# A change to a kernel

A Trainium2 kernel in raw Bass. Each change is traced through the code before it is run; then its result is given, and at the end why.

## The inputs

From the reference program:

~~~python
kernel_name = 'mk_flamingo_gated_d1_seqx_r4_3bbf6c'
~~~

The reference program's inputs, by name, type and shape:

~~~text
x: float32 [16, 256, 256]
ctx_1024: float32 [16, 256, 256]
g_xattn: float32 [1]
g_ffn: float32 [1]
L0_xattn_Wq: float32 [256, 256]
L0_xattn_bq: float32 [256]
L0_xattn_Wk: float32 [256, 256]
L0_xattn_bk: float32 [256]
L0_xattn_Wv: float32 [256, 256]
L0_xattn_bv: float32 [256]
L0_xattn_Wo: float32 [256, 256]
L0_xattn_bo: float32 [256]
L0_ffn_w_router: float32 [256, 8]
L0_ffn_w1: float32 [8, 256, 512]
L0_ffn_w3: float32 [8, 256, 512]
L0_ffn_w2: float32 [8, 512, 256]
L0_ffn_ws1: float32 [256, 512]
L0_ffn_ws3: float32 [256, 512]
L0_ffn_ws2: float32 [512, 256]
~~~

## The kernel

This version passes the check below. Parts that the changes do not touch are left out, as marked.

~~~python
from contextlib import ExitStack
import numpy as np
import concourse.bass as bass
from concourse import mybir
F32 = mybir.dt.float32
F32R = mybir.dt.float32r
I32 = mybir.dt.int32
U32 = mybir.dt.uint32
ALU = mybir.AluOpType
ACT = mybir.ActivationFunctionType
AX = mybir.AxisListType.X
P = 128
NB, L, E = 16, 256, 256
H, D = 16, 16
NX, HID = 8, 512
TC = L // P
# ... lines 17 to 19 left out
R = 3
RV = 4
RX = 7
RC = 2
AHEAD = 4
# ... lines 25 to 45 left out
LAST_X = NB - AHEAD
# ... lines 47 to 83 left out
def moved(e, sem, value):
    if isinstance(value, int) and value <= 0:
        return
    e.wait_ge(sem, value)
class Batch:
    def __init__(self, b):
        self.b = b
        self.slot = b % R
        self.turn = b // R
        self.v_slot = b % RV
        self.x_slot = b % RX
        self.c_slot = b % RC
    def n(self, per=1, k=0):
        return self.b * per + k
def build(nc, x, ctxT, gates, wT, bqk, bv, bo, wr, wall, cst, out):
    with ExitStack() as keep:
        def sem(name):
            return keep.enter_context(nc.semaphore(name))
        def sb(stack, name, shape, dt=F32):
            return stack.enter_context(nc.sbuf_tensor(name, shape, dt))
        qk_d = nc.dram_tensor("qk_d", (R, 8, P, L), F32, kind="Internal").ap()
# ... lines 105 to 114 left out
        counters = sb(keep, "counters", [P, 2, P], F32R)
# ... lines 116 to 123 left out
        with ExitStack() as a:
            wt_h = sb(a, "wt_h", [P, 3, EC, E], F32R)
            wt_l = sb(a, "wt_l", [P, 3, EC, E], F32R)
            bqk_s = sb(a, "bqk_s", [P, 4])
            bv_s = sb(a, "bv_s", [P, EC, P])
            c_s = sb(a, "c_s", [P, EC, L])
            xn_s = sb(a, "xn_s", [P, TC, E])
            xnT_h = sb(a, "xnT_h", [P, EC, L], F32R)
            xnT_l = sb(a, "xnT_l", [P, EC, L], F32R)
            c_h = [sb(a, f"c_h{i}", [P, EC, L], F32R) for i in range(RC)]
            c_l = [sb(a, f"c_l{i}", [P, EC, L], F32R) for i in range(RC)]
            qk_s = sb(a, "qk_s", [P, 8, L], F32R)
            q4 = [sb(a, f"q4_{i}", [P, H // 2, L], F32R) for i in range(R)]
            k4 = [sb(a, f"k4_{i}", [P, H // 2, L], F32R) for i in range(R)]
            x_s = [sb(a, f"x_{i}", [P, TC, E]) for i in range(RX)]
            v_s = [sb(a, f"v_{i}", [P, TC, H, PVW]) for i in range(RV)]
# ... lines 140 to 145 stand in the diff
            wo_h = sb(a, "wo_h", [P, EC, E], F32R)
            wo_l = sb(a, "wo_l", [P, EC, E], F32R)
            gbo = sb(a, "gated_bo", [P, E])
            wr_s = sb(a, "wr_s", [P, EC, NX])
            bst2 = sb(a, "bn_st2", [P, TC, 6])
            bmv2 = sb(a, "bn_mv2", [P, TC, 2])
            rstd2 = sb(a, "rstd2", [P, TC])
            mean2 = sb(a, "minus_mean2", [P, TC])
            shift2 = sb(a, "shift2", [P, TC])
            pT = sb(a, "probs_T", [P, 8, TC * L])
            wt_raw = pT[:, 0:4, :]
            oT_s = [sb(a, f"oT_{i}", [P, 4, L]) for i in range(2)]
            rsum = sb(a, "rsum", [P, TC, H])
            o_s = sb(a, "o_s", [P, TC, E])
# ... lines 160 to 162 left out
            xn2_s = [sb(a, f"xn2_{i}", [P, TC, XW]) for i in range(R)]
# ... lines 164 to 166 left out
            lgd = [sb(a, f"logits_less_max{i}", [P, TC, NX]) for i in range(R)]
            ex = [sb(a, f"router_exp{i}", [P, TC, NX]) for i in range(R)]
# ... lines 169 to 209 left out
            tabf = sb(m, "tabf", [P, TW])
        fin_h, fin_l = (u[0][:, 0:FC * TR].rearrange("p (f t) -> p f t", f=FC) for u in (w_h, w_l))
        SS = keep.enter_context(nc.psum_tensor("bank_ss", [P, 1024], F32))
        SM = keep.enter_context(nc.psum_tensor("bank_sm", [P, 1024], F32))
        bank = [SS[:, 0:512], SS[:, 512:1024], SM[:, 0:512], SM[:, 512:1024]]
        bank += [keep.enter_context(nc.psum_tensor(f"bank{i}", [P, 512], F32)) for i in range(4, 8)]
        T2, T0, T1 = bank[5], bank[6], bank[7]
        OT = [bank[4][:, 0:L], bank[4][:, L:2 * L]]
        V_RAMP, Q_RAMP = bank[4], T1
        mT_p, lg_p, rk_p = T0[0:H, 0:L], T1[:, 0:TC * NX], T2[:, 0:TC * NX]
        rk_tail = bank[4][:, 0:TC * NX]
        lg_tail = T2[:, TC * NX:2 * TC * NX]
        first_mT = (mT[0:2 * HALF, :], oT_h[0:2 * HALF, 0, :])
        psX, psY, psH1, psH3 = bank[4], bank[5], bank[2:4], bank[0:2]
# ... lines 224 to 230 stand in the diff
        k_ps = sem("k_ps"); kH_ok = sem("k_high_ok"); kh_ok = sem("kh_ok"); kl_ok = sem("kl_ok")
        v_ps = sem("v_ps"); vr_ok = sem("vr_ok");
        high_st = [sem(f"{side}_high_st") for side in "qk"]; low_st = [sem(f"{side}_low_st") for side in "qk"]; stk = [sem(f"stk{i}") for i in range(R)]
        sm_ps = sem("sm_ps"); mx_ok = sem("mx_ok"); mT_ps = sem("mT_ps"); mT_ok = sem("mT_ok")
        mrow = sem("mrow"); first_mrow = sem("first_mrow")
        ss_ps = sem("ss_ps"); exp_ok = sem("exp_ok"); pv_ps = sem("pv_ps"); ot_ok = sem("ot_ok")
        oq_ps = sem("oq_ps"); o_ok = sem("o_ok"); oT_ps = sem("oT_ps"); oTh_ok = sem("oTh_ok")
        oTl_ok = sem("oTl_ok"); op_ps = sem("op_ps"); xb_ok = sem("xb_ok")
        x2_ok = sem("x2_ok"); xn2_ok = sem("xn2_ok"); x2_st = sem("x2_st"); xT_st = sem("xT_st")
        xn2T_ps = sem("xn2T_ps"); xn2T_ok = sem("xn2T_ok"); lg_ps = sem("lg_ps"); lgc_ok = sem("lgc_ok"); pos_ok = sem("pos_ok"); lgd_ok = sem("lgd_ok")
        ex_ok = sem("ex_ok"); oh_ok = sem("oh_ok"); rk_ps = sem("rk_ps"); slot_ok = sem("slot_ok")
        sc_done = [sem(f"sc_done{k}") for k in range(2)]; acc_ok = sem("acc_ok")
        chain = sem("chain")
        cnt_ps = sem("cnt_ps"); tab_ok = sem("tab_ok"); ends_ok = sem("ends_ok"); z_first = sem("z_first"); z_done = sem("z_done");
        w_in = [sem(f"w_in{i}") for i in range(WP)]; w_used = sem("w_used"); w_ok = sem("w_ok")
        xg_in = sem("xg_in"); xs_in = [sem(f"xs_in{i}") for i in range(2)]; xt_ok = sem("xt_ok"); xh_ok = sem("xh_ok"); xl_ok = sem("xl_ok")
        h1_ps = sem("h1_ps"); h3_ps = sem("h3_ps"); sg_ok = sem("sg_ok"); g_ok = sem("g_ok")
        gh_ok = sem("gh_ok"); gl_ok = sem("gl_ok"); w2_ps = sem("w2_ps"); last_up = sem("last_up"); last_sg = sem("last_sg"); last_g = sem("last_g"); last_gh = sem("last_gh"); last_gl = sem("last_gl"); last_w2 = sem("last_w2"); last_mix = sem("last_mix"); last_st = sem("last_st")
        y_ok = sem("y_ok"); y_st = sem("y_st"); to_in = sem("to_in"); go_ok = sem("go_ok"); tok_ok = sem("tok_ok"); x2_in = sem("x2_in")
        yg_in = [sem(f"yg_in{i}") for i in range(NB)]
        spare_ok = sem("spare_ok"); mix_ok = sem("mix_ok"); o_st = [sem(f"o_st{i}") for i in range(2)]
        block = keep.enter_context(nc.Block())
        def iterations(e, one):
            for i in range(-AHEAD, NB):
# ... lines 255 to 257 left out
        def among_first(batch, n):
            return batch.b < n
        def exp_bank(b, pv):
            return SM if b == NB - 1 and pv % 2 or b == NB - 2 and pv == PAIRS - 1 else SS
        def q_bank(A):
            return Q_RAMP if among_first(A, R) else T2
        def max_bank(b, p):
            return SS if b == 0 and p % 2 else SM
# ... lines 266 to 269 left out
        def clear_behind(e, lists, done):
            for k in lists:
                z = e.value_load(tab[0:1, T_Z + k:T_Z + k + 1], min_val=0, max_val=NX * REG - 2 * TR)
                e.dma_start(xs_d[bass.ds(z, 2 * TR), :].rearrange("(t p) d -> p t d", p=P),
                            zero[:, :].unsqueeze(1).to_broadcast([P, 2 * TS, XW])).then_inc(done, 16)
# ... lines 275 to 282 left out
        def _(sp):
            def load_x(n):
                moved(sp, var1_ok, n.n(1, -1))
                sp.dma_start(x_s[n.x_slot][:, :, :], x[bass.ds(n.b, 1)].rearrange("b (t p) d -> p (b t) d", p=P)).then_inc(x_in[n.b % 2], 16)
# ... lines 287 to 308 left out
            def half_out(A, side):
                for high, done, st in ((0, (qH_ok, kH_ok)[side], high_st[side]), (2, (ql_ok, kl_ok)[side], low_st[side])):
                    moved(sp, st, A.n(16))
                    sp.wait_ge(done, A.n(1, 1))
                    c8 = 4 * side + high
                    sp.dma_start(qk_d[A.slot, c8:c8 + 2].rearrange("c p t -> p c t"), qk_s[:, c8:c8 + 2, :].bitcast(F32)).then_inc(st, 16)
            def terms_in(F, side):
                if among_first(F, R):
                    sp.wait_ge((q_zero, k_init)[side][F.b], 1)
                for st, terms, c8 in ((high_st[side], ((1, 2), (0, 1))[side], 4 * side), (low_st[side], ((0,), (2,))[side], 4 * side + 2)):
                    sp.wait_ge(st, F.n(16, 16))
                    rows = qk_d[F.slot, c8:c8 + 2].rearrange("c p t -> (c p) t").rearrange("(s j) t -> j s t", j=2 * D)
                    for term in terms:
                        dst = (q4, k4)[side][F.slot][term:P:GAP, :, :]
                        sp.dma_start(dst.bitcast(F32), rows).then_inc(stk[F.slot], 16)
# ... lines 324 to 328 left out
            def first_rows(half):
                sp.wait_ge(mT_ok, half + 1)
                for par in range(2):
                    row = ROWS * par + MROW
                    sp.dma_start(q4[0][row:row + 1, HALF * half:HALF * half + HALF, :].bitcast(F32),
                                 first_mT[half][par:2 * HALF:2, :].bitcast(F32)).then_inc((first_mrow, mrow)[half], 16)
            def one(i):
                X, Eb, A, F, C, S2, S3 = (stage(i, k) for k in (5, 4, 3, 2, 0, -2, -3))
                if C and C.b > 0:
                    max_rows(C)
                if Eb and Eb.b > R:
                    load_c(Eb)
                if S3:
                    store_turned(S3)
                if F and not among_first(F, R):
                    sp.wait_ge(ss_ps, F.n(PAIRS, -(R - 1) * PAIRS))
                    terms_in(F, 1)
                    terms_in(F, 0)
                if A:
                    half_out(A, 1)
# ... lines 349 to 352 left out
                if A:
                    half_out(A, 0)
# ... lines 355 to 360 left out
                                 xs_d[bass.ds(r, TR), FQ * fg:FQ * (fg + 1)].rearrange("(t p) d -> p t d", p=QD)).then_inc(xg_in, 16)
            def load_shared(j, done=None):
                moved(sp, xl_ok, j - 1 if done is None else done)
                sp.wait_ge(xT_st, min(NB, j + 1) * 16)
                sp.dma_start(xsT[j % 2][:, :, :].rearrange("p c t -> p (c t)"), xT_d[j]).then_inc(xs_in[j % 2], 16)
            def store_turned(b):
                sp.wait_ge(xn2T_ok, b.n(1, 1))
                sp.dma_start(xT_d[b.b], xn2T[:, :, :].rearrange("p c t -> p (c t)")).then_inc(xT_st, 16)
            def store_x2(b):
                sp.wait_ge(x2_ok, b.n(1, 1))
                moved(sp, x2_st, b.n(16))
                sp.dma_start(x2_d[b.b], x2_s[:, :, :].rearrange("p t d -> p (t d)")).then_inc(x2_st, 16)
            b0, b1, b2 = (Batch(k) for k in range(R))
            load_c(b1)
# ... lines 375 to 392 stand in the diff
            terms_in(b2, 0)
            for i in range(NB):
                one(i)
            store_turned(Batch(NB - 3))
            load_shared(2)
            store_x2(Batch(NB - 2))
            store_turned(Batch(NB - 2))
            load_shared(3)
            store_x2(Batch(NB - 1))
            load_shared(4)
            store_turned(Batch(NB - 1))
            load_shared(5)
            sp.wait_ge(ends_ok, 1)
            clear_behind(sp, (0,), z_first)
# ... lines 407 to 422 left out
            def load_rows(u):
                r = tile_row(u)
                moved(sp, y_st, u * 32)
                sp.dma_start(to[:, :].unsqueeze(2), parts(xs_d, r, TR)[:, :, E:XW].bitcast(I32), allow_slow_non_contiguous=True).then_inc(to_in, 16)
# ... lines 427 to 463 left out
        def _(pe):
# ... lines 465 to 472 left out
            def weights(batch, w):
                if among_first(batch, 1):
# ... lines 475 to 484 left out
                pe.wait_ge(xl_ok, g + 1)
                moved(pe, sg_ok, g)
                half_up(p, psH1, 0, h1_ps)
            def up3(g, p):
                moved(pe, g_ok, g)
                half_up(p, psH3, W3O, h3_ps)
            def down(g, p):
                pe.wait_ge(gl_ok, g + 1)
                pe.wait_ge(y_ok, g + 1)
                for t in range(TS):
                    r = three(psY[:, t * E:(t + 1) * E], lambda k: (gT_h[:, k, t * P:(t + 1) * P], gT_l[:, k, t * P:(t + 1) * P]),
                              lambda k: (w_h[p][:, W2O + k * E:W2O + (k + 1) * E],
                                         w_l[p][:, W2O + k * E:W2O + (k + 1) * E]), FC)
                r.then_inc(w2_ps, 1)
# ... lines 499 to 504 stand in the diff
                if pv == (0 if V.b else HALF):
                    pe.wait_ge(mrow, V.n(32, 32))
                moved(pe, exp_ok, V.n(PAIRS, pv - (V.b * PAIRS + pv > (NB - 1) * PAIRS - 2)))
                for par in range(2):
                    for half in range(TC):
                        own = slice(ROWS * par, ROWS * par + ROWS)
                        r = pe.matmul(exp_bank(V.b, pv)[:, par * 512 + half * L:par * 512 + (half + 1) * L],
                                      k4[V.slot][own, pv, half * P:(half + 1) * P], q4[V.slot][own, pv, :],
                                      start=True, stop=True)
                r.then_inc(ss_ps, 1)
            def scores_to_max(B, p):
                if p == 0:
                    pe.wait_ge(stk[B.slot], B.turn * 96 + 96)
                moved(pe, mx_ok, B.n(PAIRS, p - (among_first(B, 1) or B.b == 1 and p == 0)))
                if among_first(B, 1) and p == 1:
# ... lines 520 to 527 left out
            def values(V, g):
                if g == 0:
                    if among_first(V, RV):
                        pe.wait_ge(v_init, V.b + 1)
                    pe.wait_ge(vr_ok, max(R, V.n(1, 1)))
# ... lines 533 to 587 left out
            def logits(S3, at):
                if among_first(S3, 1):
# ... lines 590 to 592 left out
                    for k in range(EC):
                        r = pe.matmul(at[:, t * NX:(t + 1) * NX], xn2T[:, k, t * P:(t + 1) * P],
                                      wr_s[:, k, :], start=k == 0, stop=k == EC - 1)
                r.then_inc(lg_ps, 1)
            def rank(S3, at):
                pe.wait_ge(oh_ok, S3.n(1, 1))
                moved(pe, acc_ok, S3.n())
                if among_first(S3, 1):
                    pe.wait_ge(count_ok, 1)
                upper, ones = counters[:, 0, :], counters[:, 1, :]
                pe.matmul(at, ones, acc[:, :, :].rearrange("p t e -> p (t e)"), start=True, stop=False)
                r = pe.matmul(at, upper, msk[:, :, :].rearrange("p t e -> p (t e)"), start=False, stop=True)
                r.then_inc(rk_ps, 1)
            def one(i):
# ... lines 607 to 616 stand in the diff
                    if B:
                        scores_to_max(B, p)
                    if p == 0 and C and among_first(C, 1):
                        turn_first(1)
                    if p == 0 and C and not among_first(C, 1):
                        turn_max(C, S2)
                    if p == 0 and S3 and by_scalar(S3):
                        turn_norm(S3)
                    if p == 0 and S:
                        values(S, 2)
                    if p == 1 and S3:
                        logits(S3, lg_p)
                    if p == 1 and A:
                        pe.wait_ge(cl_ok, A.n(1, 1))
                        if among_first(A, R):
                            moved(pe, kh_ok, A.n())
                        else:
                            pe.wait_ge(vr_ok, A.n())
                        weights(A, 1)
                        for oc in range(EC):
# ... lines 637 to 642 stand in the diff
                            pe.wait_ge(mT_ok, C.n(1, 2))
                        if S2:
                            pe.wait_ge(oTl_ok, S2.n(1, 1))
                        else:
                            moved(pe, xnTl_ok, A.n())
                        if A.b == 0:
                            pe.wait_ge(k_in, 16)
                        transposes(T0, xn_s, xnT_ps)
                    if p == 3 and A and among_first(A, R):
                        weights(A, 2)
                        moved(pe, vr_ok, A.n())
                        for t in range(TC):
                            project_rows(V_RAMP, t, c_h[A.c_slot], c_l[A.c_slot], wt_h[:, 2], wt_l[:, 2], v_ps)
                    if p == 3 and S2:
# ... lines 657 to 667 left out
                    if p == 5 and S:
# ... lines 669 to 674 left out
                        if among_first(S, 1):
# ... lines 676 to 679 left out
                    if p == 5 and A:
                        pe.wait_ge(xnTl_ok, A.n(1, 1))
                        if among_first(A, R):
# ... lines 683 to 685 left out
                        if S3:
                            pe.wait_ge(pos_ok, S3.n(1, 1))
# ... lines 688 to 694 left out
                    if p == 7 and A and not among_first(A, R):
                        pe.wait_ge(qh_ok, A.n(1, 1))
                        for t in range(TC):
                            project_rows(T2, t, c_h[A.c_slot], c_l[A.c_slot], wt_h[:, 2], wt_l[:, 2], v_ps)
                    if p == 7 and A and A.b == 0:
                        pe.wait_ge(few_in, 64)
                        pe.wait_ge(wt_in[3], 16)
                        for k in range(EC):
                            r = pe.matmul(SS[:, 512:512 + E], bv_s[:, k, :], wt_raw[:, 3, k * E:(k + 1) * E], start=k == 0, stop=k == EC - 1)
# ... lines 704 to 733 left out
            pe.wait_ge(pos_ok, NB - 3)
# ... lines 735 to 742 left out
            for g in range(3, EARLY):
                up1(g, SHARED)
                if g == 3:
                    pe.wait_ge(acc_ok, NB)
                    pe.matmul(T0[:, 0:NX], counters[:, 1, :], acc[:, 0, :], start=True, stop=True).then_inc(cnt_ps, 1)
# ... lines 748 to 795 left out
        def _(act):
# ... lines 797 to 800 left out
            def high_context(Eb):
                act.wait_ge(c_in, Eb.n(16, 16))
                moved(act, v_ps, Eb.n(2, -2 * (RC - 1)))
                act.activation(c_h[Eb.c_slot][:, :, :], c_s[:, :, :], ACT.Copy).then_inc(ch_ok, 1)
            def clear_k(i):
                act.activation(k4[i][:, :, :], K[:, C_MROW:C_MROW + 1].unsqueeze(2).to_broadcast([P, H // 2, L]), ACT.Copy).then_inc(k_init[i], 1)
            def clear_q(i):
                act.activation(q4[i][:, :, :], zero[:, 0:1].unsqueeze(2).to_broadcast([P, H // 2, L]), ACT.Copy).then_inc(q_zero[i], 1)
# ... lines 809 to 812 left out
            def probs(V, pv):
                if pv == 0 and among_first(V, 1):
                    act.wait_ge(wtl_ok, 4)
                    act.wait_ge(bo_ps, 1)
                act.wait_ge(ss_ps, V.n(PAIRS, pv + 1))
                moved(act, pv_ps, V.n(4, pv // 2 - 1))
                act.activation(pT[:, 2 * (pv % 4):2 * (pv % 4) + 2, :].rearrange("p h t -> p (h t)"),
                               exp_bank(V.b, pv)[:, :], ACT.Exp, scale=D ** -0.5).then_inc(exp_ok, 1)
            def head_out(V, g):
                if V:
                    act.wait_ge(pv_ps, V.n(4, g + 1))
                    moved(act, oq_ps, V.n(2, -2))
                    act.activation(oT_s[V.b % 2][:, g, :], OT[g % 2], ACT.Copy).then_inc(ot_ok, 1)
            def from_bank(dst, bnk, ps, b, used, count, done):
                act.wait_ge(ps, b.n(1, 1))
                moved(act, used, count)
                act.activation(dst[:, :, :], bnk[:, :].rearrange("p (c t) -> p c t", c=EC), ACT.Copy).then_inc(done, 1)
            def first_max(half):
                act.wait_ge(mT_ps, half + 1)
# ... lines 832 to 837 stand in the diff
                for t in range(TC):
                    r = act.activation(xn2_s[S2.slot][:, t, 0:E], x2_s[:, t, :], ACT.Identity, bias=shift2[:, t:t + 1], scale=rstd2[:, t:t + 1])
                r.then_inc(xn2_ok, 1)
            def norm_out(S3):
                moved(act, xT_st, S3.n(16))
                from_bank(xn2T, T1, xn2T_ps, S3, lg_ps, S3.n(), xn2T_ok)
            def router_exp(S3):
                act.wait_ge(lgd_ok, S3.n(1, 1))
                act.activation(ex[S3.slot][:, :, :], lgd[S3.slot][:, :, :], ACT.Exp).then_inc(ex_ok, 1)
            def one(i):
                Eb, A, F, C, S, S2, S3 = (stage(i, k) for k in (4, 3, 2, 0, -1, -2, -3))
                def q_or_k(side, bnk, ps, half):
                    if half == 0:
                        act.wait_ge(ps, A.n(2, 2))
# ... lines 852 to 857 left out
                    for oc in range(EC):
                        dst = qk_s[:, 4 * side + 2 * half + oc, :]
                        r = act.activation(dst.bitcast(F32) if half else dst, bnk[:, oc * L:(oc + 1) * L], ACT.Identity,
                                           bias=bqk_s[:, 2 * side + oc:2 * side + oc + 1])
                    r.then_inc(((qH_ok, qh_ok), (kH_ok, kh_ok))[side][half], 1)
                def before(p):
                    if p == 0 and F:
                        act.wait_ge(v_ps, F.n(2, 2))
                        moved(act, pv_ps, F.n(4, -4 * (RV - 1)))
                        act.activation(v_s[F.v_slot][:, :, :, 0:D], (V_RAMP if among_first(F, R) else T2)[:, :].rearrange("p (t h d) -> p t h d", t=TC, h=H),
                                       ACT.Copy).then_inc(vr_ok, 1)
                    if p == 0 and C and among_first(C, 1):
                        first_max(1)
                    if p == 0 and C and not among_first(C, 1):
# ... lines 872 to 874 left out
                        act.activation(mT[:, :], mT_p, ACT.Copy, scale=-1.0).then_inc(mT_ok, 1)
# ... lines 876 to 879 left out
                    if p == 2 and A:
                        q_or_k(1, T2, k_ps, 0)
                    if p == 3:
                        head_out(S, 3)
                    if p == (2 if A and A.b == 0 else 3) and A:
                        from_bank(xnT_h, T0, xnT_ps, A, q_ps, A.n(2), xnTh_ok)
# ... lines 886 to 888 left out
                        q_or_k(0, q_bank(A), q_ps, 0)
                    if p == 7:
                        head_out(C, 1)
                    if p == 7 and S:
                        out_high(S)
                def behind(p):
                    if p == 0 and S3:
                        norm_out(S3)
                    if p == 2 and A:
                        q_or_k(1, T2, k_ps, 1)
                    if p == 4 and Eb:
                        if Eb.b > 0:
                            high_context(Eb)
                        if Eb.b == 2:
# ... lines 903 to 908 stand in the diff
                        norm(S2)
                    if i == SPLIT_AT and p in (1, 3, 5):
                        n = p // 2
                        act.wait_ge(w_in[n], 16)
                        act.activation(w_h0[:, part(n)], wraw[:, part(n)], ACT.Copy).then_inc(w_used, 1)
                    if i == NB - 1 and p == 1:
                        x_high_shared(0, 0)
                for p in range(PAIRS):
                    before(p)
                    V, pv = late_pair(C, S, p)
                    if V:
                        probs(V, pv)
                    behind(p)
                if A and among_first(A, R - 1):
# ... lines 923 to 926 left out
                if A and among_first(A, 1):
                    act.wait_ge(few_in, 64)
                    act.activation(gate[:, :], gt[:, :], ACT.Tanh).then_inc(gate_ok, 1)
                    act.activation(counters[:, :, :].rearrange("p n q -> p (n q)"), K[:, C_UP:C_UP + 2 * P], ACT.Copy).then_inc(count_ok, 1)
# ... lines 931 to 1021 left out
        def _(v):
# ... lines 1023 to 1036 left out
            def clear_q(i):
                v.tensor_copy(q4[i][:, :, :], zero[:, 0:1].unsqueeze(2).to_broadcast([P, H // 2, L])).then_inc(q_zero[i], 1)
            def clear_k(i):
                v.tensor_copy(k4[i][:, :, :], K[:, C_MROW:C_MROW + 1].unsqueeze(2).to_broadcast([P, H // 2, L])).then_inc(k_init[i], 1)
# ... lines 1041 to 1043 left out
            def weights_low(first, count):
                for n, w in list(enumerate(W_ORDER))[first:first + count]:
                    v.wait_ge(wth_ok, n + 1)
                    rest, high = (wt_l[:, w], wt_h[:, w]) if w < 3 else (wo_l[:, :, :], wo_h[:, :, :])
                    v.tensor_tensor(rest, wt_raw[:, w, :].rearrange("p (c n) -> p c n", c=EC), high.bitcast(F32), ALU.subtract).then_inc(wtl_ok, 1)
            def scale_gates():
                v.wait_ge(gate_ok, 1)
                link(v.tensor_scalar(gsc[:, 0:1], gate[:, 1:2], 1.0 / 3.0, None, ALU.mult))
                link(v.tensor_scalar(gsc[:, 1:2], gate[:, 1:2], 2.0 / 3.0, None, ALU.mult))
            def out_bias():
                v.wait_ge(bo_ps, 1)
                v.wait_ge(few_in, 64)
                link(v.tensor_tensor(gbo[:, :], SS[:, 512:512 + E], gbo[:, :], ALU.add))
                v.tensor_scalar(gbo[:, :], gbo[:, :], gate[:, 0:1], None, ALU.mult).then_inc(gbo_ok, 1)
            def bank_chunks(bnk):
                return bnk[:, :].rearrange("p (c t) -> p c t", c=EC)
            v.wait_ge(zero_ok, 1)
            clear_q(0)
            clear_v(0)
            def low(dst, ps, high):
                return v.tensor_tensor(dst, ps, high.bitcast(F32), ALU.subtract)
            def stats(src, st):
                for t in range(TC):
                    r = v.bn_stats(st[:, t, :], src[:, t, :])
                mark(r)
            def mean_and_variance(st, mv):
                settle(apart=True)
                for t in range(TC):
                    r = v.bn_aggr(mv[:, t, :], st[:, t, :])
# ... lines 1073 to 1080 stand in the diff
                if p == 0:
                    moved(v, mT_ps, B.n(1, 2 - R))
                v.tensor_reduce(mx[B.slot][:, :, :].rearrange("p t (q r) -> p r t q", r=2)[:, :, :, p],
                                max_bank(B.b, p)[:, :].rearrange("p (r t k) -> p r t k", r=2, t=TC), AX, ALU.max).then_inc(mx_ok, 1)
            def best_two(S3, at):
                v.wait_ge(lg_ps, S3.n(1, 1))
                for t in range(TC):
                    r = v.max(m8[:, t, :], at[:, t * NX:(t + 1) * NX])
                link(r)
                for t in range(TC):
                    r = v.max_index(top[:, t, :], m8[:, t, :], at[:, t * NX:(t + 1) * NX])
                r.then_inc(lgc_ok, 1)
                moved(v, ex_ok, S3.n(1, 1 - R))
                v.tensor_tensor(lgd[S3.slot][:, :, :], m8[:, :, :], m8[:, :, 0:1].to_broadcast([P, TC, NX]), ALU.subtract).then_inc(lgd_ok, 1)
            def masks(S3):
                v.wait_ge(lgc_ok, S3.n(1, 1))
                link(v.tensor_tensor(oh[:, :, :, :],
                                     K[:, C_TI:C_TI + NX].unsqueeze(1).unsqueeze(1).to_broadcast([P, TC, 2, NX]),
                                     top[:, :, 0:2].unsqueeze(3).to_broadcast([P, TC, 2, NX]), ALU.is_equal))
                link(v.tensor_tensor(msk[:, :, :], oh[:, :, 0, :], oh[:, :, 1, :], ALU.add))
                v.tensor_tensor(acc[:, 1, :], acc[:, 0, :].bitcast(F32), msk[:, 0, :].bitcast(F32), ALU.add).then_inc(oh_ok, 1)
            def positions(S3, at):
                v.wait_ge(rk_ps, S3.n(1, 1))
                v.tensor_tensor(pos[:, :, :], at.rearrange("p (t e) -> p t e", t=TC),
                                K[:, C_EB:C_EB + NX].unsqueeze(1).to_broadcast([P, TC, NX]), ALU.add).then_inc(pos_ok, 1)
            def list_slots(S3):
                v.wait_ge(pos_ok, S3.n(1, 1))
                link(v.tensor_tensor(pr[:, :, :, :], oh[:, :, :, :], pos[:, :, :].unsqueeze(2).to_broadcast([P, TC, 2, NX]), ALU.mult))
# ... lines 1109 to 1116 left out
            def score_weights(S3):
                settle()
                v.scalar_tensor_tensor(wts[:, S3.n(TC):S3.n(TC, TC), :], ex[S3.slot][:, :, 0:2], gsc[:, 1:2],
                                       rec[:, :].unsqueeze(2).to_broadcast([P, TC, 2]), ALU.mult, ALU.mult)
            def residual(S2):
# ... lines 1122 to 1124 left out
                v.scalar_tensor_tensor(x2_s[:, :, :], T1[:, :].rearrange("p (t d) -> p t d", t=TC), gate[:, 0:1],
                                       x_s[S2.x_slot][:, :, :], ALU.mult, ALU.add).then_inc(x2_ok, 1)
# ... lines 1127 to 1129 left out
            def residual_variance(S2):
                mean_and_variance(bst2, bmv2)
                add_eps(bmv2, var2_ok)
            def norm(S2):
                v.wait_ge(rstd2_ok, S2.n(1, 1))
                moved(v, sc_done[1], S2.n(32, 32 - R * 32))
                for t in range(TC):
                    r = v.tensor_scalar(xn2_s[S2.slot][:, t, 0:E], x2_s[:, t, :], bmv2[:, t, 0:1], rstd2[:, t:t + 1], ALU.subtract, ALU.mult)
                r.then_inc(xn2_ok, 1)
            def divide(S):
# ... lines 1140 to 1144 left out
                for qc, bnk in enumerate((T0, T1)):
                    r = v.tensor_tensor(o_s[:, qc, :].rearrange("p (h d) -> p h d", d=D),
                                        bnk[:, :].rearrange("p (h w) -> p h w", w=PVW)[:, :, 0:D],
                                        rsum[:, qc, :].unsqueeze(2).to_broadcast([P, H, D]), ALU.mult)
                r.then_inc(o_ok, 1)
            def out_low(S):
                v.wait_ge(oTh_ok, S.n(1, 1))
                low(oT_l[:, :, :], bank_chunks(T0), oT_h[:, :, :]).then_inc(oTl_ok, 1)
            def one(i):
                Eb, A, B, S, S2, S3, S4 = (stage(i, k) for k in (4, 3, 1, -1, -2, -3, -4))
                def stats_ahead():
                    v.wait_ge(x_in[Eb.b % 2], 16 * (Eb.b // 2) + 16)
                    stats(x_s[Eb.x_slot], bst)
                def variance_ahead():
                    moved(v, xn_ok, Eb.n())
# ... lines 1160 to 1168 stand in the diff
                        residual(S2)
                    if p == 5 and S2:
                        residual_variance(S2)
                    if p == 6 and S:
                        divide(S)
                    if p == 7 and S2 and not by_scalar(S2):
                        norm(S2)
                def behind(p):
                    if p == 0 and Eb and Eb.b != R:
                        stats_ahead()
                    if p == 0 and S4:
                        score_sum(S4)
                        score_weights(S4)
# ... lines 1182 to 1187 stand in the diff
                    if p == 3 and A:
                        v.wait_ge(xnTh_ok, A.n(1, 1))
                        low(xnT_l[:, :, :], bank_chunks(T0), xnT_h[:, :, :]).then_inc(xnTl_ok, 1)
                    if p == 4 and S2:
                        residual_stats(S2)
                    if p == 4 and S3:
                        positions(S3, rk_p)
                    if p == 5 and i == NB - 1:
                        list_slots(S3)
                        score_sum(S3)
                        score_weights(S3)
                    if p == 7 and S:
                        out_low(S)
                    if i == NB - 1 and p in (0, 1, 3):
                        n = (0, 1, None, 2)[p]
                        v.wait_ge(w_used, n + 1)
                        v.tensor_tensor(w_l0[:, part(n)], wraw[:, part(n)], w_h0[:, part(n)].bitcast(F32), ALU.subtract).then_inc(w_ok, 1)
# ... lines 1205 to 1211 left out
                if Eb and Eb.b == 0:
# ... lines 1213 to 1217 left out
                if A and among_first(A, R - 1):
# ... lines 1219 to 1224 left out
                if A and A.b == R:
                    clear_v(R)
# ... lines 1227 to 1237 left out
            def gated(g):
# ... lines 1239 to 1241 left out
                for n in range(2):
                    r = v.tensor_tensor(gg[:, 2 * n:2 * n + 2, :].rearrange("p f t -> p (f t)"),
                                        sg[:, 2 * n:2 * n + 2, :].rearrange("p f t -> p (f t)"), psH3[n][:, :], ALU.mult)
# ... lines 1245 to 1287 left out
            link(v.tensor_tensor(tge[:, :, :], cnt[:, :].unsqueeze(2).to_broadcast([P, NX, NTHR]),
                                 K[:, C_THR:C_THR + NTHR].unsqueeze(1).to_broadcast([P, NX, NTHR]), ALU.is_gt))
# ... lines 1290 to 1292 left out
            link(v.tensor_tensor(tpe[:, :, :], before, ntl[:, :].unsqueeze(1).to_broadcast([P, NX, NX]), ALU.mult))
# ... lines 1294 to 1299 left out
            link(v.tensor_tensor(dlt[:, :], tend[:, :], ntl[:, :], ALU.subtract))
            v.tensor_scalar(tabf[:, T_B:T_B + NX], dlt[:, :], float(EARLY), None, ALU.add)
            link(v.tensor_tensor(tgt[:, :, :], tend[:, :].unsqueeze(1).to_broadcast([P, NR, NX]),
                                 K[:, C_TI:C_TI + NR].unsqueeze(2).to_broadcast([P, NR, NX]), ALU.is_le))
            v.tensor_reduce(te_n[:, :], tgt[:, :, :], AX, ALU.add)
            link(v.tensor_tensor(tpr[:, :, :], tgt[:, :, :], ntl[:, :].unsqueeze(1).to_broadcast([P, NR, NX]), ALU.mult))
            link(v.tensor_reduce(tb_n[:, :], tpr[:, :, :], AX, ALU.add))
            link(v.tensor_scalar(te_n[:, :], te_n[:, :], float(NX - 1), float(REG), ALU.min, ALU.mult))
            link(v.tensor_tensor(tb_n[:, :], K[:, C_TI:C_TI + NR], tb_n[:, :], ALU.subtract))
            link(v.scalar_tensor_tensor(tabf[:, T_ROW:T_ROW + NR], tb_n[:, :], float(TR), te_n[:, :], ALU.mult, ALU.add))
# ... lines 1310 to 1316 left out
            v.wait_ge(pos_ok, NB)
# ... lines 1318 to 1336 left out
            def add_early(j):
                r = v.scalar_tensor_tensor(x2a[:, j, :], ysh[:, j, :], gsc[:, 0:1], x2a[:, j, :], ALU.mult, ALU.add)
                mark(r)
            def add_late(j):
                v.wait_ge(w2_ps, end + (j + 1 - EARLY))
                v.scalar_tensor_tensor(x2a[:, j, :], psY[:, :], gsc[:, 0:1], x2a[:, j, :], ALU.mult, ALU.add).then_inc(y_ok, 1)
            def mix(b):
# ... lines 1344 to 1346 left out
                for t in range(TS):
                    r = v.scalar_tensor_tensor(yg[:, b, t, 0, :], yg[:, b, t, 0, :], wts[:, TS * b + t, 0:1],
                                               x2a[:, b, t * E:(t + 1) * E], ALU.mult, ALU.add)
                link(r)
                moved(v, o_st[b % 2], (b // 2) * 16)
                for t in range(TS):
                    r = v.scalar_tensor_tensor(o_o[b % 2][:, t, :], yg[:, b, t, 1, :], wts[:, TS * b + t, 1:2],
                                               yg[:, b, t, 0, :], ALU.mult, ALU.add)
                r.then_inc(mix_ok, 1)
            def add_pair(b, k):
                v.wait_ge(yg_in[b], 16)
                settle()
                for t in range(TS):
                    at = x2a[:, b, t * E:(t + 1) * E]
                    r = v.scalar_tensor_tensor(at, yg[:, b, t, k, :], wts[:, TS * b + t, k:k + 1], at, ALU.mult, ALU.add)
# ... lines 1362 to 1369 left out
            for j in range(EARLY, NB):
# ... lines 1371 to 1376 left out
                else:
                    v.wait_ge(gl_ok, end + (j - EARLY))
                    for n in range(2):
                        v.wait_ge(last_up, n + 1)
                        v.wait_ge(last_sg, n + 1)
                        v.tensor_tensor(gg[:, 2 * n:2 * n + 2, :].rearrange("p f t -> p (f t)"),
                                        sg[:, 2 * n:2 * n + 2, :].rearrange("p f t -> p (f t)"), psH3[n][:, :], ALU.mult).then_inc(last_g, 1)
# ... lines 1384 to 1398 left out
            v.scalar_tensor_tensor(o_o[b % 2][:, :, :].rearrange("p t d -> p (t d)"), psY[:, :], gsc[:, 0:1], x2a[:, b, :], ALU.mult, ALU.add).then_inc(mix_ok, 1)
            b = NB - 1
            v.wait_ge(o_st[b % 2], (b // 2) * 16)
            for t in range(TS):
                v.wait_ge(last_w2, t + 1)
                v.scalar_tensor_tensor(o_o[b % 2][:, t, :], (psX, psH1[0])[t][:, t * E:(t + 1) * E], gsc[:, 0:1],
                                       x2a[:, b, t * E:(t + 1) * E], ALU.mult, ALU.add).then_inc(last_mix, 1)
        @block.gpsimd
        def _(po):
# ... lines 1408 to 1410 left out
            def cut(k, p, tiles=None, which=range(WP)):
                for i in which:
                    po.wait_ge(w_in[i], 16 * (k + 1))
                    if tiles is not None and i == 0:
# ... lines 1415 to 1417 left out
                    for half in range(2):
                        at = slice(part(i).start + half * WSZ // WP // 2, part(i).start + (half + 1) * WSZ // WP // 2)
                        r = po.tensor_tensor(w_l[p][:, at], wraw[:, at], w_h[p][:, at].bitcast(F32), ALU.subtract)
# ... lines 1421 to 1429 left out
            def root(mv, rs, asked, b, done):
                po.wait_ge(asked, b.n(1, 1))
                po.tensor_tensor(rs[:, :], mv[:, :, 1], power[:, :].to_broadcast([P, TC]), ALU.pow).then_inc(done, 1)
            def add_bias(S2):
                if among_first(S2, 1):
                    po.wait_ge(gbo_ok, 1)
                xr = x_s[S2.x_slot]
                po.tensor_tensor(xr[:, :, :], xr[:, :, :], gbo[:, :].unsqueeze(1).to_broadcast([P, TC, E]), ALU.add).then_inc(xb_ok, 1)
# ... lines 1438 to 1451 left out
            def one(i):
                Eb, A, S2, S3, S4 = (stage(i, k) for k in (4, 3, -2, -3, -4))
                def leave_low(side, high_ok, done):
                    po.wait_ge(high_ok, A.n(1, 1))
                    high, rest = (qk_s[:, 4 * side + 2 * half:4 * side + 2 * half + 2, :] for half in range(2))
                    po.tensor_tensor(rest, rest.bitcast(F32), high.bitcast(F32), ALU.subtract).then_inc(done, 1)
# ... lines 1458 to 1463 left out
                if i in BIAS_AT:
                    for b in BIAS_AT[i]:
                        add_bias(Batch(b))
                def context_low():
                    po.wait_ge(ch_ok, Eb.n(1, 1))
                    po.tensor_tensor(c_l[Eb.c_slot][:, :, :], c_s[:, :, :], c_h[Eb.c_slot][:, :, :].bitcast(F32), ALU.subtract).then_inc(cl_ok, 1)
                def norm_terms():
                    root(bmv2, rstd2, var2_ok, S2, rstd2_ok)
                    if by_scalar(S2):
                        po.wait_ge(rstd2_ok, S2.n(1, 1))
                        po.tensor_tensor(shift2[:, :], mean2[:, :], rstd2[:, :], ALU.mult).then_inc(shift2_ok, 1)
                if Eb and among_first(Eb, R) and Eb.b > 0:
                    context_low()
                if Eb:
# ... lines 1478 to 1492 stand in the diff
                    load_w(0, Eb.b - NB // 2)
                if S2 and not Eb:
                    norm_terms()
                if A and not among_first(A, 1):
                    leave_low(0, qh_ok, ql_ok)
                if i == NB - 1:
                    for n in range(WP):
                        load_w(1, n)
                if S4:
                    scatter(S4, 1)
                if i == NB - 1:
                    scatter(S3, 0)
            iterations(po, one)
            x13, x14, x15 = (Batch(NB - k) for k in (3, 2, 1))
# ... lines 1507 to 1510 left out
            root(bmv2, rstd2, var2_ok, x14, rstd2_ok)
# ... lines 1512 to 1515 left out
            root(bmv2, rstd2, var2_ok, x15, rstd2_ok)
# ... lines 1517 to 1592 left out
~~~

## The check

Each version is built for the chip and then run in the instruction-level simulator with its race detector on. The run must end, and the outputs must be finite and agree with the reference within bounds. A version can fail by a data race, a semaphore race, a deadlock, NaN or inf, wrong values, a read of memory that it has not written, or a refusal by the build. The simulator fills memory that was never written with NaN and refuses most reads of bytes that still belong to an earlier tile.

## Change 1, to the kernel above

~~~diff
--- before.py
+++ after.py
@@ -140,6 +140,8 @@
             bst = sb(a, "bn_st", [P, TC, 6])
             bmv = sb(a, "bn_mv", [P, TC, 2])
             rstd = sb(a, "rstd", [P, TC])
+            mean1 = sb(a, "minus_mean1", [P, TC])
+            shift1 = sb(a, "shift1", [P, TC])
             power = sb(a, "power", [P, 1])
             mx = [sb(a, f"row_max_{i}", [P, TC, H]) for i in range(R)]
             mT = sb(a, "minus_max_T", [H, L], F32R)
@@ -224,7 +226,7 @@
         k_in = sem("k_in"); wt_in = [sem(f"wt_in{w}") for w in range(4)]; wth_ok = sem("wth_ok"); wtl_ok = sem("wtl_ok"); few_in = sem("few_in"); bqk_in = sem("bqk_in")
         zero_ok = sem("zero_ok"); q_zero = [sem(f"q_zero{i}") for i in range(R)]; k_init = [sem(f"k_init{i}") for i in range(R)]; v_init = sem("v_init"); gate_ok = sem("gate_ok"); count_ok = sem("count_ok"); bo_ps = sem("bo_ps"); gbo_ok = sem("gbo_ok")
         x_in = [sem(f"x_in{i}") for i in range(2)]; c_in = sem("c_in")
-        var1_ok = sem("var1_ok"); rstd1_ok = sem("rstd1_ok"); var2_ok = sem("var2_ok"); rstd2_ok = sem("rstd2_ok"); shift2_ok = sem("shift2_ok")
+        var1_ok = sem("var1_ok"); rstd1_ok = sem("rstd1_ok"); shift1_ok = sem("shift1_ok"); var2_ok = sem("var2_ok"); rstd2_ok = sem("rstd2_ok"); shift2_ok = sem("shift2_ok")
         xn_ok = sem("xn_ok"); xc_ok = sem("xc_ok"); xnT_ps = sem("xnT_ps"); xnTh_ok = sem("xnTh_ok"); xnTl_ok = sem("xnTl_ok")
         ch_ok = sem("ch_ok"); cl_ok = sem("cl_ok")
         q_ps = sem("q_ps"); qH_ok = sem("q_high_ok"); qh_ok = sem("qh_ok"); ql_ok = sem("ql_ok")
@@ -375,18 +377,18 @@
             load_x(b2)
             half_out(b0, 1)
             terms_in(b0, 1)
+            half_out(b0, 0)
             load_c(b2)
-            half_out(b0, 0)
+            terms_in(b0, 0)
             load_x(Batch(3))
-            terms_in(b0, 0)
             half_out(b1, 1)
+            half_out(b1, 0)
+            terms_in(b1, 1)
             load_c(Batch(3))
-            terms_in(b1, 1)
-            half_out(b1, 0)
+            terms_in(b1, 0)
+            half_out(b2, 1)
+            first_rows(0)
             load_x(Batch(4))
-            terms_in(b1, 0)
-            first_rows(0)
-            half_out(b2, 1)
             half_out(b2, 0)
             first_rows(1)
             terms_in(b2, 1)
@@ -499,6 +501,9 @@
             def keep_warm(at, n):
                 for k in range(n):
                     pe.matmul(at, wt_h[:, 1, 0, 0:P], wt_h[:, 1, :, :].rearrange("p c n -> p (c n)"), start=True, stop=True)
+            def keep_late(n):
+                for k in range(n):
+                    pe.matmul(T2[:, 0:2 * P], counters[:, 0, :], counters[:, :, :].rearrange("p n q -> p (n q)"), start=True, stop=True)
             def scores_to_exp(V, pv):
                 if pv == 0 and V.b == 0:
                     pe.wait_ge(first_mrow, 32)
@@ -607,10 +612,15 @@
                 A, B, C, S, S2, S3 = (stage(i, k) for k in (3, 1, 0, -1, -2, -3))
                 for p in range(PAIRS):
                     V, pv = late_pair(C, S, p)
+                    if i == NB - 1 and p == 0:
+                        pe.wait_ge(pos_ok, NB - AHEAD)
+                        keep_late(8)
                     if V:
                         scores_to_exp(V, pv)
+                    if i == NB - 1 and p == 0:
+                        keep_late(8)
                     if B and among_first(B, 1) and p == 0:
-                        keep_warm(SS[:, 0:512], 4)
+                        keep_warm(SS[:, 0:512], 7)
                     if B and among_first(B, 1) and p == HALF + 1:
                         pe.wait_ge(xnTl_ok, A.n(1, 1))
                         turn_first(0)
@@ -637,6 +647,8 @@
                             project(T2, 1, oc, c_h[A.c_slot], c_l[A.c_slot], k_ps)
                     if p == 2 and S:
                         values(S, 3)
+                    if p == 2 and A and A.b == 1:
+                        keep_warm(SS[:, 0:512], 7)
                     if p == 2 and A:
                         pe.wait_ge(xn_ok, A.n(1, 1))
                         if C:
@@ -832,6 +844,12 @@
                 act.activation(first_mT[half], T0[0:2 * HALF, 0:L], ACT.Copy, scale=-1.0).then_inc(mT_ok, 1)
             def out_high(S):
                 from_bank(oT_h, T0, oT_ps, S, op_ps, S.n(2), oTh_ok)
+            def norm_ahead(Eb):
+                act.wait_ge(shift1_ok, Eb.n(1, 1 - R))
+                act.wait_ge(xnT_ps, Eb.n())
+                for t in range(TC):
+                    r = act.activation(xn_s[:, t, :], x_s[Eb.x_slot][:, t, :], ACT.Identity, bias=shift1[:, t:t + 1], scale=rstd[:, t:t + 1])
+                r.then_inc(xn_ok, 1)
             def norm(S2):
                 act.wait_ge(shift2_ok, S2.n(1, 1))
                 moved(act, sc_done[1], S2.n(32, 32 - R * 32))
@@ -903,6 +921,8 @@
                             clear_q(1)
                     if p == 4 and S3:
                         router_exp(S3)
+                    if p == 5 and Eb and not among_first(Eb, R):
+                        norm_ahead(Eb)
                     if p == 6 and A:
                         q_or_k(0, q_bank(A), q_ps, 1)
                     if p == 7 and S2 and by_scalar(S2):
@@ -1073,8 +1093,7 @@
                 mark(r)
             def add_eps(mv, done):
                 settle()
-                if mv is bmv2:
-                    v.tensor_scalar(mean2[:, :], mv[:, :, 0], -1.0, None, ALU.mult)
+                v.tensor_scalar((mean2 if mv is bmv2 else mean1)[:, :], mv[:, :, 0], -1.0, None, ALU.mult)
                 v.tensor_scalar(mv[:, :, 1], mv[:, :, 1], 1e-5, None, ALU.add).then_inc(done, 1)
             def row_max(B, p):
                 v.wait_ge(sm_ps, B.n(PAIRS, p + 1))
@@ -1160,9 +1179,6 @@
                     mean_and_variance(bst, bmv)
                     add_eps(bmv, var1_ok)
                 def before(p):
-                    if p == 0 and Eb and Eb.b == R:
-                        stats_ahead()
-                        variance_ahead()
                     if p == 2 and S3:
                         best_two(S3, lg_p)
                     if p == 4 and S2:
@@ -1182,6 +1198,10 @@
                     if p == 1 and S4:
                         list_slots(S4)
                     if p == 1 and Eb and Eb.b != R:
+                        variance_ahead()
+                    if p == 1 and Eb and Eb.b == R:
+                        stats_ahead()
+                    if p == 2 and Eb and Eb.b == R:
                         variance_ahead()
                     if p == 2 and S3:
                         masks(S3)
@@ -1478,15 +1498,19 @@
                     root(bmv, rstd, var1_ok, Eb, rstd1_ok)
                     if Eb.b == 0:
                         context_low()
-                    moved(po, xnT_ps, Eb.n())
-                    po.tensor_tensor(xn_s[:, :, :], x_s[Eb.x_slot][:, :, :], bmv[:, :, 0:1].to_broadcast([P, TC, E]), ALU.subtract).then_inc(xc_ok, 1)
+                    if among_first(Eb, R):
+                        moved(po, xnT_ps, Eb.n())
+                        po.tensor_tensor(xn_s[:, :, :], x_s[Eb.x_slot][:, :, :], bmv[:, :, 0:1].to_broadcast([P, TC, E]), ALU.subtract).then_inc(xc_ok, 1)
                     if A and among_first(A, 1):
                         leave_low(0, qh_ok, ql_ok)
                     if S2:
                         norm_terms()
                     po.wait_ge(rstd1_ok, Eb.n(1, 1))
-                    po.wait_ge(xc_ok, Eb.n(1, 1))
-                    po.tensor_tensor(xn_s[:, :, :], xn_s[:, :, :], rstd[:, :].unsqueeze(2).to_broadcast([P, TC, E]), ALU.mult).then_inc(xn_ok, 1)
+                    if among_first(Eb, R):
+                        po.wait_ge(xc_ok, Eb.n(1, 1))
+                        po.tensor_tensor(xn_s[:, :, :], xn_s[:, :, :], rstd[:, :].unsqueeze(2).to_broadcast([P, TC, E]), ALU.mult).then_inc(xn_ok, 1)
+                    else:
+                        po.tensor_tensor(shift1[:, :], mean1[:, :], rstd[:, :], ALU.mult).then_inc(shift1_ok, 1)
                 if Eb and not among_first(Eb, R):
                     context_low()
                 if Eb and NB // 2 <= Eb.b < NB // 2 + WP:
~~~

### Trace

1. The hunks in order.
 - Two SBUF tensors `mean1`, `shift1`, [P, TC] fp32.
 - Semaphore `shift1_ok`.
 - SP prologue: `half_out`, `terms_in`, `load_c`, `load_x`, `first_rows` in a new order.
 - PE `keep_late`: dummy matmuls into `T2[:, 0:256]` from `counters`.
 - PE `one`: `keep_late(8)` twice at i=15, p=0, behind `pos_ok >= 12`; `keep_warm` on SS bank 0 goes from 4 to 7.
 - PE `keep_warm(SS[:, 0:512], 7)` at p=2 for A.b == 1.
 - ACT `norm_ahead`, called in `behind(5)` for Eb.b >= 3.
 - DVE `add_eps` also writes `mean1`.
 - DVE statistics of batch 3 move from `before(0)` to `behind(1)` and `behind(2)`.
 - Pool: subtract and multiply remain for b < 3; for later b it writes `shift1`.

2. Values of `norm_ahead`. The wait is `shift1_ok >= Eb.n(1, 1 - R)`, so b=3 asks 1, b=8 asks 6 and b=15 asks 13. Pool increments once per batch from 3, giving 1, 6 and 13. `xnT_ps >= Eb.n()` asks 3 for b=3, which means the transposes of batches 0 to 2 have finished reading `xn_s`. The counts agree. The result x·rstd − mean·rstd equals the old subtract-then-multiply up to rounding.

3. Who writes the operands before ACT reads them? `x_s[b]` is loaded on `x_in`, waited by `stats_ahead`, then `var1_ok`, then `root` with `rstd1_ok`, then `po.wait_ge(rstd1_ok, ...)`, then `shift1_ok`. The chain reaches ACT for x, `rstd` and `shift1`. `mean1` is written by the DVE instruction just before the one that carries `var1_ok`; the Trainium skill's vector page calls the engine strict FIFO, with the pipeline emptied before the next operation starts, so that increment also covers `mean1`.

4. Can Pool overwrite `rstd` or `shift1` for b+1 while ACT still reads b? Pool's program order does not protect them. `root` for b+1 waits `var1_ok >= b+2`. DVE reaches that in `variance_ahead`, which has `moved(v, xn_ok, Eb.n())`, that is `xn_ok >= b+1`. That increment is now on ACT's last activation of `norm_ahead(b)`. The same wait protects `mean1`. Closed.

5. `xn_ok` has two producers: Pool for 0 to 2, ACT from 3. Could an ACT increment meet a wait meant for Pool's? `norm_ahead(3)` waits `xnT_ps >= 3`, which PE raises only after `xn_ok >= 3`. The increments are therefore totally ordered.

6. `add_bias` writes `x_s[b]` in place on Pool without waiting for `xn_ok`. Formerly Pool also did the normalisation read; now ACT does. `BIAS_AT` is left out. At the head of iteration i, Pool has passed `root` of batch i+3 in iteration i-1, hence `var1_ok >= i+4` and `xn_ok >= i+3`: batches up to i+2 are normalised. At the end, batch 15: `leave_low(0, qh_ok, ql_ok)` at i=12 waits `qh_ok` of 15, which follows its transposes. For a bias of b at iteration b-2 or later the order holds. The residual consumes it at iteration b+2, so such a place is the natural one, though the table cannot be checked. `load_x` into the slot comes seven batches later, behind `var1_ok`, which orders it after the normalisation read.

7. Does ACT deadlock at `behind(5)`? Pool runs `norm_terms` before `shift1`, so for i=8 ACT waits on `var2_ok` of S2=6. DVE gives that at `before(5)` after `residual` at p=4, from PE's output projection around p=3. PE up to p=4 needs exponentials through p=3, and ACT issues `probs` for p=5 before `behind(5)`. No printed edge returns to ACT after `behind(5)`. The Pool wait on `ch_ok` comes after `shift1`, and ACT's `high_context` sits at p=4. The first trip, i=-1, has no S2; it needs `var1_ok >= 4` from DVE `behind(2)`, after row maxima of batch 0, which need `stk[0] >= 96`.

8. SP order for those terms: both halves of b0 and `terms_in(b0, 0)` stand before `load_x(3)`, which asks `var1_ok >= 2`. Batch 0's q and k come from i=-3 and need neither c2 nor x3. `half_out(b1, 0)` now precedes `load_c(3)`; `ql_ok` of b1 follows Pool's i=-2 work on Eb=2, whose c2 and x2 are already loaded. `load_c(3)` precedes `half_out(b2, 0)`, whose Pool producer at i=-1 first runs `context_low` of batch 3. `half_out(b2, 1)` needs only k from i=-1, p=2, so `first_rows(0)` behind it still gets `mT_ok >= 1` from p=5. `load_x(4)` after that feeds `stats_ahead` at i=0, p=0. No cycle appears.

9. Store counts under the new order: `terms_in(b1, 1)` waits `high_st >= 32` before `half_out(b2, 1)` raises it to 48; q likewise, `terms_in(b1, 0)` before `half_out(b2, 0)`. Neither semaphore has an increment in flight past its wait. `half_out(b1, 0)` follows `terms_in(b0, 0)`.

10. Moving batch 3's statistics: `variance_ahead` waits `xn_ok >= 3`, Pool's product of i=-2. Its `x_in` wait is met by `load_x(3)`. `bst` is touched by DVE alone.

11. `keep_late` at i=15: T2's earlier readers are `positions` (`rk_p`), k, q and v copies. The last A is 15 at i=12 and the last F is 15 at i=13. `pos_ok >= 12` means S3=11 at i=14 has been read. PE already rewrote T2 by `rank` in i=13 and 14, and the next reader is batch 12's `positions`, behind `rk_ps`. That `rank` starts with `start=True`, which by the Trainium skill's PSUM page clears the bits of the bank, so the dummy values are overwritten. `counters` was waited for by `count_ok` in the first `rank`. The width 256 fits a bank, and `pos_ok` 12 depends on PE only through i=14, so there is no hang.

12. `keep_warm` at i=-2 writes SS bank 0; B does not exist there. The bias read uses `SS[:, 512:768]`, another bank. `wt_h[:, 1]` was waited for by `weights(A, 1)` at i=-3. At i=-1, p=0, no DVE read of SS bank 0 is pending, since b0 uses SS only at odd p.

13. Legality: `shift1` is an SBUF-only Pool multiply; ACT takes [P, 1] scale and bias. Two [P, 2] tensors are small, and one semaphore is added. Forecast: a pass. The riskiest access is ACT's read of `rstd`, `shift1` and `x_s`, closed by `moved(v, xn_ok, Eb.n())` ahead of the next `var1_ok`; the unseen `BIAS_AT` is the remaining doubt.

Verdict before the run: it passes the check (chance of passing: 80 in 100).

### Result

The version passed the check. It also gave the right result on a Trainium2 chip.

## Why change 1 passed

A near version failed with a data race:

~~~text
RaceCondition: Single-core race (core 0)
READ(wt_h) without proper synchronization with prior op WRITE(xsT_1) that updates xs_in1 to 16, but this READ only waited on xs_in1 >= 0. The prior op is SDMA packets on HWDGE queue of SP (qSPDynamicHW) engines 0,1,2,3,4,5,6,7,8,9,10,11,12,13,14,15 (#260 on engine 0).
Prior Instruction I-621 :  SP DMACopy wait:S[xT_st]>=32 out=[dt.float32@xsT_1_set:[[512, 128], [1, 512]]] in=[dt.float32@xT_d_set+65536:[[512, 128], [1, 512]]] queue=qSPDynamicHW mode=Copy oob_is_err=True cce_op=AluOpType.bypass single_packet=False ant_dge_precooked=True  update:S[xs_in1]+=16
[cut]
~~~

From that version to this one:

~~~diff
--- before.py
+++ after.py
@@ -502,4 +502,7 @@
                 for k in range(n):
                     pe.matmul(at, wt_h[:, 1, 0, 0:P], wt_h[:, 1, :, :].rearrange("p c n -> p (c n)"), start=True, stop=True)
+            def keep_late(n):
+                for k in range(n):
+                    pe.matmul(T2[:, 0:2 * P], counters[:, 0, :], counters[:, :, :].rearrange("p n q -> p (n q)"), start=True, stop=True)
             def scores_to_exp(V, pv):
                 if pv == 0 and V.b == 0:
@@ -612,9 +615,9 @@
                     if i == NB - 1 and p == 0:
                         pe.wait_ge(pos_ok, NB - AHEAD)
-                        keep_warm(T2[:, :], 4)
+                        keep_late(8)
                     if V:
                         scores_to_exp(V, pv)
                     if i == NB - 1 and p == 0:
-                        keep_warm(T2[:, :], 4)
+                        keep_late(8)
                     if B and among_first(B, 1) and p == 0:
                         keep_warm(SS[:, 0:512], 7)
~~~

The change's easiest place to break is the pair of PE fillers at `i == NB - 1`, p = 0. By then SP may already be loading data for the next phase into bytes that belonged to the attention phase. Inside `load_shared(1)` the only wait is `xT_st >= min(NB, 2) * 16 = 32`, and none is on a semaphore that PE raises; the place of the call is left out.

The near version's message shows such a load: a write to `xsT_1` behind `xT_st>=32`, conflicting with a read of `wt_h` that only waited on `xs_in1 >= 0`. The reader's instruction is cut, but the two versions differ only in the two `keep_warm(T2[:, :], 4)` calls, whose operands are `wt_h`, and in the `keep_late` that replaces them. The race went away with those calls, so the read was theirs. `wt_h` is allocated on `a`, and the last printed projection using it is for batch 15 at i = 12. The placement of `xsT` is left out; the message implies the overlap.

In this version `keep_late` reads only `counters`, allocated with `sb(keep, ...)`, so its bytes stay its own to the end. In the printed code ACT writes them once and raises `count_ok`, which PE waits for in its first `rank`. The output is safe too: `pos_ok >= 12` puts DVE's latest read of T2 before the fillers, and `rank` restarts the bank with `start=True`.

The rule comes from the message and the code: an added read must fall inside its operand's lifetime, even when its result is discarded.

The trace in hindsight. The forecast was right, but step 11, which decided the filler, tested T2, `count_ok` and the bank width; it never set the `keep` allocation of `counters` against `wt_h` on `a`, the real risk.

Step 3 gives a false reason for a conclusion that held: "the pipeline emptied before the next operation starts". The words "strict FIFO" are not on the vector page either. The Trainium skill's vector page calls the drain "not a data-visibility fence" and says an instruction that is not held starts earlier. That the increment covers `mean1` is borne out by the clean run, for the checker, and by the right result on the chip.

Step 6 rested on the left-out `BIAS_AT`; the pass closes that doubt for the simulator. The counts in steps 2, 4, 8 and 9 hold.

To carry over. When filler matmuls are added near the end of a phase, check that their operands' bytes are still theirs at that point and not already the target of a next-phase load, as well as checking the bank they write.
